# A change to a kernel

A Trainium2 kernel in raw Bass. Each change is traced through the code before it is run; then its result is given, and at the end why.

## The inputs

From the reference program:

~~~python
kernel_name = 'mk_gnn_preln_d4_gnn_r8_08e29d'
~~~

The reference program's inputs, by name, type and shape:

~~~text
x: float32 [12500, 16]
src: int32 [412500]
dst: int32 [412500]
edge_attr_16: float32 [412500, 16]
edge_type_8: int32 [412500]
edge_type_90: int32 [412500]
L0_gnn_W1: float32 [16, 96]
L0_gnn_a_src1: float32 [3, 32]
L0_gnn_a_dst1: float32 [3, 32]
L0_gnn_b1: float32 [96]
L0_gnn_W2: float32 [96, 32]
L0_gnn_a_src2: float32 [1, 32]
L0_gnn_a_dst2: float32 [1, 32]
L0_gnn_b2: float32 [32]
L0_gnn_Wf: float32 [32, 16]
L0_gnn_bf: float32 [16]
L1_gnn_W1: float32 [8, 16, 16]
L1_gnn_root1: float32 [16, 16]
L1_gnn_b1: float32 [16]
L1_gnn_W2: float32 [8, 16, 16]
L1_gnn_root2: float32 [16, 16]
L1_gnn_b2: float32 [16]
L2_gnn_W1: float32 [64, 32]
L2_gnn_b1: float32 [64]
L2_gnn_W2: float32 [16, 64]
L2_gnn_b2: float32 [16]
L3_gnn_Ws: float32 [16, 16]
L3_gnn_Wa: float32 [1, 48]
L3_gnn_weight: float32 [30, 16, 16]
L3_gnn_w_comp: float32 [90, 30]
~~~

## The kernel

This version passes the check below. Parts that the changes do not touch are left out, as marked.

~~~python
from contextlib import ExitStack
import numpy as np
import concourse.bass as bass
from concourse import mybir
F32 = mybir.dt.float32
BF16 = mybir.dt.bfloat16
F16 = mybir.dt.float16
F32R = mybir.dt.float32r
I16 = mybir.dt.int16
I32 = mybir.dt.int32
ALU = mybir.AluOpType
ACT = mybir.ActivationFunctionType
AX = mybir.AxisListType
P = 128
N, FD = 12500, 16
E = 412500
NT = -(-N // P)
NP = NT * P
J = 52
EP = 2 * J * -(-E // (P * 2 * J))
NCH = EP // J
# ... lines 22 to 32 left out
QC = 4
NQ = NPE // QC
# ... lines 35 to 50 left out
    def sb(self, name, shape, dt=F32):
        return self.stack.enter_context(self.nc.sbuf_tensor(f"{self.name}_{name}", shape, dt))
# ... lines 53 to 68 left out
class Order:
    def __init__(self, eng, sem, base=0):
        self.eng, self.sem, self.base, self.n = eng, sem, base, 0
    def step(self, ins):
        self.n += 1
        ins.then_inc(self.sem, 1)
    def link(self, ins):
        self.step(ins)
        self.eng.wait_ge(self.sem, self.base + self.n)
# ... lines 78 to 85 left out
def set_up(nc, a, g):
    with Stage(nc, "setup") as s:
# ... lines 88 to 94 left out
        stored, iotas, zeroed, zero_ready, ready, dve_o, pool_o = (
            s.sem(n) for n in ("stored", "iotas", "zeroed", "zero_ready", "ready", "dve", "pool"))
        n_zero = len(g.to_zero)
        with nc.Block() as block:
# ... lines 99 to 113 left out
            def _(pool):
                pool.iota(iota_n[:, :], pattern=[[P, NT]], base=0, channel_multiplier=1).then_inc(iotas, 1)
                pool.iota(iota_j[:, :], pattern=[[1, P]], base=0, channel_multiplier=0).then_inc(iotas, 1)
                pool.iota(iota_p[:, :], pattern=[[0, 1]], base=0, channel_multiplier=EP).then_inc(iotas, 1)
                pool.iota(g.first_row[:, :], pattern=[[0, 1]], base=0, channel_multiplier=EP).then_inc(iotas, 1)
                pool.iota(g.lane_i[:, :], pattern=[[0, 1]], base=0, channel_multiplier=1).then_inc(iotas, 1)
# ... lines 120 to 169 left out
        in_, word_ready, low_ready, high_ready, few_ready, eighth_ready, stored, dve_o = (
            s.sem(n) for n in ("in", "word_ready", "low_ready", "high_ready", "few_ready", "eighth_ready", "stored",
                               "dve"))
# ... lines 173 to 219 left out
        dve_o = s.sem("dve")
# ... lines 221 to 251 left out
def gather_nodes(pool, table, index, width, into, got):
    for t in range(NT):
        pool.indirect_dma_start(into[:, t, 0:width], None, table, rows(index[:, t:t + 1])).then_inc(got, 16)
def node_ranges(nc, g):
    n_rows = P * CSPLIT
    dst_rows = g.dst_d.rearrange("p (k c) -> (p k) c", k=CSPLIT)
    with Stage(nc, "ranges") as r:
        cnt, row_f, row_i = r.sb("cnt", [P, NT]), r.sb("rowf", [P, NT]), r.sb("rowi", [P, NT], I32)
        node_g, cnt_g, seen = r.sb("node", [P, GT]), r.sb("cntg", [P, GT]), r.sb("seen", [P, n_rows])
        with Stage(nc, "heads") as s:
            line, ones = s.sb("line", [1, n_rows]), s.sb("ones", [1, P])
            heads, heads_ps = s.sb("heads", [P, n_rows]), s.ps("headsp", [P, n_rows])
            in_, ones_ready, spread_, dve_o = s.sem("in"), s.sem("ones_ready"), s.sem("spread"), s.sem("dve")
# ... lines 265 to 298 left out
        with Stage(nc, "limits") as s:
            total, before, t = s.sb("total", [P, NT]), s.sb("before", [P, NT]), s.sb("t", [P, NT])
# ... lines 301 to 309 left out
            with nc.Block() as block:
# ... lines 311 to 333 left out
                def _(dve):
# ... lines 335 to 340 left out
                    dve.tensor_copy(t[:, :], total[:, :]).then_inc(totalled, 1)
# ... lines 342 to 397 left out
        dve_o, by_node_out = s.sem("dve"), s.sem("by_node_out")
# ... lines 399 to 402 left out
            first = s.sb("first", [P, node_table.shape[1]])
# ... lines 404 to 461 left out
                def turn(i, last=False):
                    for k in range(2):
                        pe.wait_ge(turned_sb[k], i + 2)
                        if k == 0 or not last:
                            turn_group(i + k, 1 - k)
                        pe.wait_ge(copied[k], i + 1)
                        if shares:
                            pe.wait_ge(first_copied[k], i + 1)
                        for t, n, at, c, w in pieces:
                            ins = pe.matmul(y_ps[k][n][:, at:at + w], turned[k][:, t * P:(t + 1) * P],
                                            weights[0:width, c:c + w], start=True, stop=True)
                        ins.then_inc(product[k], 1)
# ... lines 474 to 484 left out
                def turn(i, first=False):
                    for k in range(2):
                        act.wait_ge(turned_ps[k], i + 1)
                        act.wait_ge(product[k], i + 1)
                        for n in range(len(xt_ps)):
                            w = min(4, T - 4 * n) * P
                            last = act.copy(turned[k][:, n * 4 * P:n * 4 * P + w], xt_ps[n][0:width, 0:w])
                        last.then_inc(turned_sb[k], 1)
                        if shares and not (first and k == 0):
                            copy_first(i - 1 + k, 1 - k)
# ... lines 495 to 540 left out
def spread(nc, g, name, values, node_table, expand, width):
# ... lines 542 to 545 left out
        first = s.sb("first", [P, w_t])
# ... lines 547 to 553 left out
                def turn(i, first):
                    for k in range(2):
                        if not first:
                            dve.wait_ge(out[k], i * (16 * GT))
                        grp = bass.ds((i * 2 + k) * GT, GT)
                        dve.tensor_copy(row_g[k][:, :], g.start_row[:, grp])
                        dve.tensor_copy(vals[k][:, :, :], values[:, grp, :]).then_inc(staged[k], 1)
# ... lines 561 to 584 left out
def drain_some(pool, g, gathered, turn, cols, j, each=DRAIN):
# ... lines 586 to 591 left out
class EdgeBuffers:
# ... lines 593 to 595 left out
        self.index = [s.sb(f"index{k}", [P, J], I32) for k in range(2)]
# ... lines 597 to 603 left out
    def load(self, sp):
        self.stage.grant(sp)
        def turn(i, first):
            for k in range(2):
                if not first:
                    sp.wait_ge(self.gathered[k], i * (16 * self.cols))
                sp.dma_start(self.index[k][:, :], chunk(self.index_d, i, k)).then_inc(self.index_in[k], 16)
                sp.wait_ge(self.done[k], i + 1)
                for n, e in enumerate(self.extras):
                    sp.dma_start(self.extra[k][n][:, :, :], chunk(e, i, k)).then_inc(self.extra_in[k], 16)
# ... lines 614 to 652 left out
class SplitTable:
# ... lines 654 to 660 left out
    def split(self, dve, o):
# ... lines 662 to 670 left out
        dve.wait_ge(o.sem, o.base + o.n)
        for n in range(cut.pieces):
# ... lines 673 to 677 left out
            if n < cut.pieces - 1:
                dve.wait_ge(o.sem, o.base + o.n)
# ... lines 680 to 682 left out
class At:
    def __init__(self, turn, k):
        self.turn, self.k, self.c = turn, k, turn * 2 + k
    def next(self):
        return At(self.turn, 1) if self.k == 0 else At(self.turn + 1, 0)
    def prev(self):
        return At(self.turn, 0) if self.k == 1 else At(self.turn - 1, 1)
    def is_first(self):
        return isinstance(self.turn, int) and self.turn == 0
class Finder:
# ... lines 693 to 698 left out
        self.first_col, self.groups, self.halves = J - columns, columns // QC, columns // self.each
# ... lines 700 to 748 left out
    def take(self, dve, o, a, n, into, fresh=False):
# ... lines 750 to 762 left out
        dve.tensor_reduce(out, self.picked[:, :, :, :], AX.X, ALU.add).then_inc(self.taken, 1)
    def fetch(self, dve, o, a, n, into, first=False, last=False):
# ... lines 765 to 776 left out
    def all_taken(self, dve, a):
        dve.wait_ge(self.taken, a.c * self.halves + self.halves)
    def find(self, pe, a, n, first=False):
# ... lines 780 to 782 left out
        if not (first and n < self.slots):
            pe.wait_ge(self.taken, H + 1 - self.reuse(a, n, self.halves))
# ... lines 785 to 822 left out
def attention_pass(nc, g, name, heads, width, columns, sources, table, expand, sums_d, kinds=False, to_zero=(),
# ... lines 824 to 827 left out
    W = width + heads
    JG = J - columns
    with Stage(nc, name) as s:
        rows_t = [s.sb(f"rows{k}", [P, J, table.shape[1]]) for k in range(2)]
        index = [s.sb(f"index{k}", [P, J], I32) for k in range(2)]
# ... lines 833 to 852 left out
        dve_o, rows_used, done, dropped, raised = (s.sem(n) for n in ("dve", "rows_used", "done", "dropped", "raised"))
# ... lines 854 to 862 left out
        with nc.Block() as block:
            @block.sync
            def _(sp):
                def turn(a, fresh=False):
                    i, k = a.turn, a.k
                    if not fresh:
                        sp.wait_ge(gathered[k], i * (16 * JG))
                    sp.dma_start(index[k][:, :], chunk(g.src_id, i, k)).then_inc(index_in[k], 16)
                    f.load(sp, a, fresh)
                    if not fresh:
                        sp.wait_ge(done, a.c - 1)
                    sp.dma_start(keep_in[k][:, :], chunk(g.keep_d, i, k)).then_inc(edges_in[k], 16)
                    sp.dma_start(dst_in[k][:, :, :], chunk(by_edge(expand), i, k)).then_inc(edges_in[k], 16)
                    if kinds:
                        sp.dma_start(kind_in[k][:, :], chunk(g.type8_d, i, k)).then_inc(edges_in[k], 16)
# ... lines 878 to 901 left out
            def _(dve):
# ... lines 903 to 912 left out
                def spread(o, a):
                    i, k = a.turn, a.k
                    dve.wait_ge(edges_in[k], i * (16 * loads) + 16 * loads)
                    o.link(dve.tensor_copy(keep_ps, keep_in[k][:, :]))
                    for h in range(heads):
                        scan_sum(dve, dst_part[k][:, :, h], keep_ps, dst_in[k][:, :, h],
                                 dst_part[1 - k][:, J - 1, h:h + 1])
                    o.link(dve.tensor_scalar(penalty[:, :], keep_in[k][:, :], -1.0, BIG, ALU.add, ALU.mult))
# ... lines 921 to 986 left out
                def turn(o, a, fetches=True, first=False, last=False):
                    old = a.prev()
# ... lines 989 to 1012 left out
                base, per = o.n, 2 * (f.halves + 13 + (1 if kinds else 0) + (0 if head_w is None else 2))
# ... lines 1014 to 1050 left out
                def turn(a, stores=True, last=False):
                    f.build_low(act, a, 1)
                    if stores:
                        store(a.prev().prev())
                    early = f.halves // f.groups > 2
                    if early:
                        raise_(a.prev())
                    f.build_low(act, a, 2)
                    if not early:
                        raise_(a.prev())
                    f.build_rest(act, a, range(3, f.groups))
                    if not last:
                        f.build_low(act, a.next(), 0)
# ... lines 1064 to 1092 left out
        line_in, dve_o, scanned, line_out, before_in, cleared, own_in, mended, put, dropped, raised = (
            s.sem(n) for n in ("line_in", "dve", "scanned", "line_out", "before_in", "cleared", "own_in", "mended",
                               "put", "dropped", "raised"))
# ... lines 1096 to 1188 left out
def layer_norm(nc, g, name):
    with Stage(nc, name) as s:
        sq, total, mean, var, std = s.sb("sq", [P, NT, FD]), *(s.sb(n, [P, NT]) for n in ("tot", "mean", "var", "std"))
        dve_o, var_ready, root = s.sem("dve"), s.sem("var_ready"), s.sem("root")
        x, h = g.x[:, :, :], g.h[:, :, :]
        wide = [P, NT, FD]
        with nc.Block() as block:
            @block.vector
            def _(dve):
# ... lines 1198 to 1203 left out
                dve.tensor_scalar(var[:, :], total[:, :], 1.0 / FD, 1e-5, ALU.mult, ALU.add).then_inc(var_ready, 1)
# ... lines 1205 to 1212 left out
def attention_weights(nc, g, name, w, a_src, a_dst, into, rows_w, heads, width):
    hw = heads * width
    with Stage(nc, name) as s:
        both, prod = s.sb("both", [rows_w, 2, hw]), s.sb("prod", [rows_w, 2, hw])
        in_, dve_o = s.sem("in"), s.sem("dve")
# ... lines 1218 to 1232 left out
def finish_attention(nc, g, name, sums_d, table, bias, heads, width, into, counts=None, shared=False):
    hw = heads * width
    sw = hw + 2 * heads
    with Stage(nc, name) as s:
# ... lines 1237 to 1244 left out
        dve_o = s.sem("dve")
# ... lines 1246 to 1254 left out
        with nc.Block() as block:
# ... lines 1256 to 1272 left out
            def _(dve):
# ... lines 1274 to 1315 left out
                per = 24 if shared else 28
# ... lines 1317 to 1348 left out
        first, first_v = s.sb("first", [P, cols]), s.sb("firstv", [P, vw])
# ... lines 1350 to 1454 left out
def relation_pass(nc, g, name, table, index_d, sums_d, h, spread_w, expand=None):
    first = expand is not None
# ... lines 1457 to 1460 left out
    with Stage(nc, name) as s:
# ... lines 1462 to 1485 left out
        dve_o = s.sem("dve")
# ... lines 1487 to 1502 left out
        with nc.Block() as block:
            @block.sync
            def _(sp):
                b.stage.grant(sp)
                def turn(i, k, fresh):
                    if not fresh:
                        sp.wait_ge(b.gathered[k], i * (16 * JP))
                    sp.dma_start(b.index[k][:, :], chunk(b.index_d, i, k)).then_inc(b.index_in[k], 16)
                    if not fresh:
                        sp.wait_ge(low_built, i * (2 * NQ) + (k - 1) * NQ)
                    sp.dma_start(low[k][:, :], low_v[bass.ds(i * 2 + k, 1), JP * P:J * P].rearrange("o m -> (o m)")
                                 .partition_broadcast(P)).then_inc(low_in[k], 16)
                    if not fresh:
                        sp.wait_ge(b.done[k], i + 1)
                    for n, e in enumerate(b.extras):
                        sp.dma_start(b.extra[k][n][:, :, :], chunk(e, i, k)).then_inc(b.extra_in[k], 16)
# ... lines 1519 to 1527 left out
            def _(dve):
# ... lines 1529 to 1551 left out
                def weigh(o, G, k, q):
                    dve.wait_ge(dve_o, o.base + o.n)
# ... lines 1554 to 1573 left out
                def share(o, i, k):
                    if first:
# ... lines 1576 to 1581 left out
                        dve.tensor_reduce(norm[k][:, :], hot[k][:, :, :], AX.X, ALU.add).then_inc(norm_ready[k], 1)
# ... lines 1583 to 1627 left out
                def turn(o, i, begin=False):
                    for k in range(2):
                        for q in range(NQ):
                            step(o, i, k, q, begin)
                            old = not (begin and k == 0)
# ... lines 1633 to 1655 left out
                base, per = o.n, 2 * ((5 if first else 4) + NQ + 1)
# ... lines 1657 to 1700 left out
                def turn(i, begin=False):
                    for k in range(2):
                        for q in range(NQ):
                            step(i, k, q, begin)
                            if q == 1 and not (begin and k == 0):
                                count(i - 1 + k, 1 - k)
# ... lines 1707 to 1720 left out
            def _(act):
# ... lines 1722 to 1740 left out
                def turn(i, begin=False, end=False):
                    for k in range(2):
                        for q in range(NQ):
# ... lines 1744 to 1751 left out
                            if not (begin and at < 1):
                                copy_turned(i * (2 * NQ) + at - 1, at - 1, fresh=begin and at < 3)
                            if q == 4 and not (begin and k == 0):
                                b.store_chunk(act, acc, i - 1 + k, 1 - k)
                build_low(0, 0, 0, 0, fresh=True)
                turn(0, begin=True)
                with act.Fori(1, NCH // 2 - 1) as i:
# ... lines 1759 to 1766 left out
def reciprocal_counts(nc, g, name, counts, node_table):
    with Stage(nc, name) as s:
        dve_o, ready, out_ = s.sem("dve"), s.sem("ready"), s.sem("out")
        with nc.Block() as block:
            @block.vector
            def _(dve):
                o = Order(dve, dve_o)
# ... lines 1774 to 1782 left out
def finish_relation(nc, g, name, agg, root_part, bias, into, last):
    wide = [P, NT, FD]
    with Stage(nc, name) as s:
        exps, top, total, log = s.sb("exps", wide), *(s.sb(n, [P, NT]) for n in ("top", "total", "log"))
        dve_o, shifted, raised, summed, logged = (s.sem(n) for n in ("dve", "shifted", "raised", "summed", "logged"))
        with nc.Block() as block:
            @block.vector
            def _(dve):
                o = Order(dve, dve_o)
                v = agg[:, :, :]
                o.link(dve.tensor_tensor(v, v, g.has[:, :].unsqueeze(2).to_broadcast(wide), ALU.mult))
                o.link(dve.tensor_tensor(v, v, root_part[:, :, :], ALU.add))
                o.link(dve.tensor_tensor(v, v, bias.unsqueeze(1).to_broadcast(wide), ALU.add))
# ... lines 1796 to 1798 left out
                o.link(dve.tensor_reduce(top[:, :], v, AX.X, ALU.max))
                dve.tensor_tensor(v, v, top[:, :].unsqueeze(2).to_broadcast(wide), ALU.subtract).then_inc(shifted, 1)
                dve.wait_ge(raised, 1)
                dve.tensor_reduce(total[:, :], exps[:, :, :], AX.X, ALU.add).then_inc(summed, 1)
                dve.wait_ge(logged, 1)
                o.link(dve.tensor_tensor(v, v, log[:, :].unsqueeze(2).to_broadcast(wide), ALU.subtract))
                dve.tensor_tensor(g.x[:, :, :], g.x[:, :, :], v, ALU.add)
            @block.scalar
            def _(act):
                if last:
# ... lines 1809 to 1811 left out
                    act.activation(log[:, :], total[:, :], ACT.Ln).then_inc(logged, 1)
SS = 40
SC = J - SS
STEPS = 20
NQ13 = J // QC
# ... lines 1817 to 1822 stand in the diff
        low_i, low, bits = s.sb("lowi", [P, 1], I32), s.sb("low", [P, 1]), s.sb("bits", [P, 1], I32)
        power, under, over = s.sb("power", [P, 1]), s.sb("under", [P, 1]), s.sb("over", [P, 1])
        dve_o = s.sem("dve")
        with nc.Block() as block:
            @block.vector
            def _(dve):
                o = Order(dve, dve_o)
# ... lines 1830 to 1842 left out
def sheaf_pass(nc, g, name, w1, w2, b1, b2, values, table, expand, sums_d):
    F2, W = 2 * FD, FD + 1
    MW = FD + 2
    per_table = SC // NSUM
    with Stage(nc, name) as s:
        rows_t = [s.sb(f"rows{k}", [P, J, W]) for k in range(2)]
        index = [s.sb(f"index{k}", [P, J], I32) for k in range(2)]
        keep_in = [s.sb(f"keep{k}", [P, J]) for k in range(2)]
        src_in = [s.sb(f"src{k}", [P, SC]) for k in range(2)]
        dst_in = [s.sb(f"dst{k}", [P, J, W]) for k in range(2)]
        eighth_in, within_in = ([s.sb(f"{n}{k}", [P, SS]) for k in range(2)] for n in ("eighth", "within"))
        all_src = s.sb("allsrc", [P, SC * P], I16)
        same = [s.sb(f"same{k}", [P, SC, P], F32R) for k in range(2)]
        sums = [s.sb(f"sums{k}", [P, J, FD]) for k in range(2)]
        filled = [s.sb(f"filled{k}", [P, J, W]) for k in range(2)]
        ends = [s.sb(f"ends{k}", [P, J, F2]) for k in range(2)]
        v, prod, once = s.sb("v", [P, J, F2]), s.sb("prod", [P, J, F2]), s.sb("once", [P, J, F2])
        twice = s.sb("twice", [P, J, F2])
        dots, inv2 = s.sb("dots", [P, J, 2]), s.sb("inv2", [P, J, 2])
        pieces = [s.sb(f"piece{k}", [P, 2, J, MW], F32R) for k in range(2)]
        within_hot = s.sb("withinhot", [P, SS, E8])
        masked = [s.sb(f"masked{r}", [P, 2, 2, E8, FD], F32R) for r in range(4)]
        eighths, none = s.sb("eighths", [P, N8], F16), s.sb("none", [P, AB], BF16)
# ... lines 1866 to 1868 left out
        spare_f, place = s.sb("spare", [P, 1]), s.sb("place", [P, SC])
        offset = [s.sb(f"offset{k}", [P, SC]) for k in range(2)]
        to_row = [s.sb(f"torow{k}", [P, SC], I32) for k in range(2)]
        to_add = [s.sb(f"toadd{k}", [P, SC, MW]) for k in range(2)]
# ... lines 1873 to 1876 left out
        ends_ps, added_ps = turned_ps[:, 0:P], turned_ps[:, P:P + SC * MW].rearrange("p (j w) -> p j w", w=MW)
        hidden_ps, v_ps = s.ps("hiddenp", [P, QC * P]), s.ps("vp", [P, QC * F2])
        misc_ps = s.ps("miscp", [P, 512])
        keep_ps = [misc_ps[:, k * J:(k + 1) * J] for k in range(2)]
        dots_ps = misc_ps[:, 2 * J:4 * J].rearrange("p (j n) -> p j n", n=2)
        scale_ps = [misc_ps[:, (4 + 2 * k) * J:(6 + 2 * k) * J].rearrange("p (j n) -> p j n", n=2) for k in range(2)]
        (dve_o, ends_ready, ends_turned, ends_copied, hid_ready, hid_done, v_ready, v_used, squared, cut, shortened,
         same_ready, added, added_out, summed_dst, numbered, none_ready, hot_built, hot_cast, hot_used, masked_ready, closed,
         taken_out, block_turned, block_copied, out_stored) = (
            s.sem(n) for n in ("dve", "ends_ready", "ends_turned", "ends_copied", "hid_ready", "hid_done", "v_ready",
                               "v_used", "squared", "cut", "shortened", "same_ready", "added", "added_out",
# ... lines 1888 to 1903 left out
        with nc.Block() as block:
            @block.sync
            def _(sp):
                s.grant(sp)
                def turn(a, fresh=False):
                    i, k = a.turn, a.k
                    if not fresh:
                        sp.wait_ge(gathered[k], i * (16 * J))
                    sp.dma_start(index[k][:, :], chunk(g.src_id, i, k)).then_inc(index_in[k], 16)
                    if not fresh:
                        sp.wait_ge(same_ready, a.c - 1)
                    sp.dma_start(keep_in[k][:, :], chunk(g.keep_d, i, k)).then_inc(edges_in[k], 16)
                    sp.dma_start(src_in[k][:, :], chunk(g.src_fd, i, k)[:, SS:]).then_inc(edges_in[k], 16)
                    sp.dma_start(dst_in[k][:, :, :], chunk(by_edge(expand), i, k)).then_inc(edges_in[k], 16)
                turn(At(0, 0), fresh=True)
                turn(At(0, 1), fresh=True)
                with sp.Fori(1, NCH // 2) as i:
# ... lines 1921 to 1923 left out
                out = prod[:, :, :].rearrange("p j f -> p (j f)").rearrange("p (b w) -> p b w", w=P)
# ... lines 1925 to 1931 left out
            def _(pool):
# ... lines 1933 to 1937 left out
                def gather(a, j):
                    pool.indirect_dma_start(rows_t[a.k][:, j, :], None, table, rows(index[a.k][:, j:j + 1]))\
                        .then_inc(gathered[a.k], 16)
                def scatter(a, n, first=False):
# ... lines 1942 to 1955 left out
                def turn(gathers=None, scatters=None, first=False):
                    if gathers is not None:
                        ready_to_gather(gathers)
                    for j in range(J):
                        if gathers is not None and scatters is not None:
                            n = j * STEPS // J
                            if n > 0 and n > (j - 1) * STEPS // J:
                                pool.wait_ge(hot_used, scatters.c * SS + 2 * n)
# ... lines 1964 to 1971 stand in the diff
                    ready_to_gather(a, fresh=True)
                    for j in range(J):
# ... lines 1974 to 1976 left out
                turn(gathers=At(2, 0), scatters=At(0, 0), first=True)
                turn(gathers=At(2, 1), scatters=At(0, 1), first=True)
                with pool.Fori(2, NCH // 2 - 1) as i:
                    for k in range(2):
                        turn(gathers=At(i + 1, k), scatters=At(i - 1, k))
                for t in (NCH // 2 - 2, NCH // 2 - 1):
                    for k in range(2):
                        turn(scatters=At(t, k))
# ... lines 1985 to 1988 left out
            def _(dve):
                o = Order(dve, dve_o)
# ... lines 1991 to 1993 left out
                dve.memset(once[:, :, 0:2], 0.0)
                o.link(dve.tensor_copy(twice[:, :, 0:2], marks[:, :].unsqueeze(1).to_broadcast([P, J, 2])))
                for k in range(2):
                    dve.tensor_copy(pieces[k][:, 0, :, FD:], twice[:, :, 0:2])
                    dve.tensor_copy(pieces[k][:, 1, :, FD:], once[:, :, 0:2])
# ... lines 1999 to 2001 left out
                def halves(t):
                    return t[:, :, :].rearrange("p j (n c) -> p j n c", n=2)
                def wide(t):
                    return t.unsqueeze(3).to_broadcast([P, J, 2, FD])
# ... lines 2006 to 2013 left out
                def mask(a, n):
# ... lines 2015 to 2019 left out
                    for c in range(2):
                        j = 2 * n + c
                        last = dve.tensor_tensor(masked[(a.k * STEPS + n) % 4][:, :, c, :, :],
# ... lines 2023 to 2026 left out
                def fill(a, cs):
                    for c in cs:
                        last = scan_sum(dve, filled[a.k][:, :, c], keep_ps[a.k], dst_in[a.k][:, :, c],
                                        filled[1 - a.k][:, J - 1, c:c + 1])
                    return last
                def begin(o, a):
# ... lines 2033 to 2041 stand in the diff
                    dve.tensor_copy(scale_ps[k][:, :, 1], rows_t[k][:, :, FD])
                    o.link(dve.tensor_copy(ends[k][:, :, FD:F2], filled[k][:, :, 0:FD]))
                    dve.sem_inc(ends_ready, 1)
                def take_v(a, m):
                    dve.wait_ge(v_ready, a.c * NQ13 + m + 1)
                    dve.tensor_tensor(v[:, m * QC:(m + 1) * QC, :], v_ps[:, :].rearrange("p (c w) -> p c w", c=QC),
                                      b2.unsqueeze(1).to_broadcast([P, QC, F2]), ALU.add).then_inc(v_used, 1)
                def compare(o, a, js):
                    if js.start == 0:
                        dve.wait_ge(all_in, a.c * 16 + 16)
                        if not early(a, 2):
                            dve.wait_ge(added, a.c - 1)
# ... lines 2054 to 2056 left out
                    if js.stop == SC:
                        o.step(dve.tensor_scalar(offset[a.k][:, :], src_in[a.k][:, :], spare_f[:, :], None,
                                                 ALU.subtract))
                        o.link(last)
                        dve.sem_inc(same_ready, 1)
# ... lines 2062 to 2089 stand in the diff
                        dve.wait_ge(shortened, c * 2 + 1)
                        o.link(dve.tensor_tensor(twice[:, :, 0:FD], twice[:, :, 0:FD], pieces[k][:, 0, :, 0:FD],
                                                 ALU.subtract))
                        dve.sem_inc(cut, 1)
                def sum_by_dst(o, a, half):
                    i, k = a.turn, a.k
                    if half == 0 and not a.is_first():
                        dve.wait_ge(stored[k], i * 16)
                    for c in range(half * FD // 2, (half + 1) * FD // 2):
                        last = scan_sum(dve, sums[k][:, :, c], keep_ps[k], twice[:, :, FD + c],
                                        sums[1 - k][:, J - 1, c:c + 1])
                    if half == 1:
                        o.link(last)
                        dve.sem_inc(summed_dst, 1)
                def find_within(o, a):
                    dve.wait_ge(cuts_in[a.k], a.turn * 32 + 32)
                    if not early(a, 1):
                        dve.wait_ge(masked_ready, a.c * STEPS)
# ... lines 2108 to 2111 left out
                def find_places(o, a):
# ... lines 2113 to 2115 left out
                    o.link(dve.tensor_scalar(place[:, :], to_add[k][:, :, FD], limits[:, 0:1], None, ALU.is_lt))
                    o.link(dve.scalar_tensor_tensor(place[:, :], to_add[k][:, :, FD + 1], limits[:, 1:2], place[:, :],
                                                    ALU.is_lt, ALU.mult))
# ... lines 2119 to 2142 stand in the diff
                            build_hot(old, 0)
                        if moves and n >= STEPS - SC:
# ... lines 2145 to 2164 stand in the diff
                    last = dve.tensor_copy(total[:, n * AB:(n + 1) * AB], by_src_ps[n][:, 0:AB])
                last.then_inc(taken_out, 1)
            @block.tensor
            def _(pe):
# ... lines 2169 to 2171 left out
                def add_by_source(a, n):
                    pe.wait_ge(masked_ready, a.c * STEPS + n + 1)
                    for c in range(2):
                        j = 2 * n + c
                        pe.wait_ge(hot_cast, a.c * SS + j + 1)
                        for part in range(2):
                            stationary = masked[(a.k * STEPS + n) % 4][:, part, c, :, :].rearrange("p l f -> p (l f)")
# ... lines 2179 to 2201 left out
                def unhide(a, m, first=False):
# ... lines 2203 to 2206 left out
                    for c in range(QC):
                        last = pe.matmul(v_ps[:, c * F2:(c + 1) * F2],
                                         hidden[(a.k * NQ13 + m) % 2][:, c * P:(c + 1) * P], w2, start=True, stop=True)
                    last.then_inc(v_ready, 1)
                def add_alike(a, spun):
# ... lines 2212 to 2216 left out
                    for j in range(SC):
# ... lines 2218 to 2221 left out
                def turn(a, moves=True, adds=True, first=False, spun=None):
                    for n in range(STEPS):
                        if adds:
                            add_by_source(older(a), n)
                        if adds and n == 1:
                            add_alike(older(a), a.c if spun is None else spun)
                        if moves and 4 <= n < 4 + NQ13:
                            spin(a, n - 4, first)
                        if moves and 5 <= n < 5 + NQ13:
                            hide(a, n - 5, first)
                        if moves and 6 <= n < 6 + NQ13:
                            unhide(a, n - 6, first)
                turn(At(0, 0), adds=False, first=True)
                turn(At(0, 1), adds=False)
                turn(At(1, 0))
                turn(At(1, 1))
                with pe.Fori(2, NCH // 2) as i:
                    for k in range(2):
                        turn(At(i, k))
                for k in range(2):
                    turn(At(NCH // 2, k), moves=False, spun=NCH)
                for n in range(4):
                    last = pe.matmul(by_src_ps[n][:, 0:AB], none[:, 0:P], none[:, :], start=False, stop=True)
                last.then_inc(closed, 1)
                pe.wait_ge(taken_out, 1)
                pe.wait_ge(added_out, NCH)
                total = v[:, :, :].rearrange("p j f -> p (j f)")
                for b in range(blocks):
                    if b > 0:
                        pe.wait_ge(block_copied, b)
                    w = min(P, N8 - b * P)
                    pe.transpose(ends_ps[0:w, :], total[:, b * P:b * P + w], g.ident[:, :]).then_inc(block_turned, 1)
            @block.scalar
            def _(act):
# ... lines 2256 to 2274 left out
                def shorten(a, n):
                    act.wait_ge(cut, a.c * 2 + n + 1)
                    if n == 0 and not early(a, 2):
                        act.wait_ge(added, a.c - 1)
                    act.copy(pieces[a.k][:, n, :, 0:FD], twice[:, :, 0:FD]).then_inc(shortened, 1)
# ... lines 2280 to 2293 left out
                def turn(a, reflects=True, moves=True, adds=True, first=False):
                    old = a.prev()
                    for n in range(STEPS):
                        if adds and n < STEPS - 1:
                            cast(older(a), n + 1)
                        if reflects and n == STEPS - 1:
                            cast(old, 0)
                        if reflects and n == 0:
                            act.wait_ge(v_used, old.c * NQ13 + NQ13)
                            act.activation(once[:, :, :], v[:, :, :], ACT.Square).then_inc(squared, 1)
                        if adds and n == 1:
                            take_added(older(a))
                        if reflects and n == 2:
                            load_cuts(old)
                        if moves and n == 2:
                            load_all(a)
                        if moves and 4 <= n < 4 + NQ13:
# ... lines 2311 to 2319 stand in the diff
                turn(At(0, 0), reflects=False, adds=False, first=True)
                turn(At(0, 1), adds=False)
                turn(At(1, 0))
                turn(At(1, 1))
                with act.Fori(2, NCH // 2) as i:
                    for k in range(2):
                        turn(At(i, k))
                turn(At(NCH // 2, 0), moves=False)
                turn(At(NCH // 2, 1), moves=False, reflects=False)
                out = prod[:, :, :].rearrange("p j f -> p (j f)")
# ... lines 2330 to 2355 left out
def finish_sheaf(nc, g, name, agg, values):
    wide = [P, NT, FD]
    tables = [g.by_src_summed, *(t for ts in g.by_src for t in ts)]
    with Stage(nc, name) as s:
        parts = [s.sb(f"part{n}", wide) for n in range(len(tables))]
        in_ = [s.sem(f"in{n}") for n in range(len(tables))]
        dve_o, got = s.sem("dve"), s.sem("got")
        with nc.Block() as block:
# ... lines 2364 to 2371 left out
            def _(dve):
                o = Order(dve, dve_o)
                v, total = agg[:, :, :], parts[0][:, :, :]
                dve.wait_ge(in_[0], 16)
                for n in range(1, len(tables)):
                    dve.wait_ge(in_[n], 16)
                    o.link(dve.tensor_tensor(total, total, parts[n][:, :, :], ALU.add))
                dve.wait_ge(got, 16 * NT)
                o.link(dve.tensor_tensor(v, v, g.has[:, :].unsqueeze(2).to_broadcast(wide), ALU.mult))
                o.link(dve.tensor_tensor(v, v, total, ALU.add))
                o.link(dve.tensor_tensor(v, v, values[:, :, FD:].to_broadcast(wide), ALU.mult))
# ... lines 2383 to 2466 left out
        dve_o, w_split, placed = s.sem("dve"), s.sem("w_split"), s.sem("placed")
# ... lines 2468 to 2538 left out
    def look(self, pe, a, n, first=False):
# ... lines 2540 to 2564 left out
def typed_attention_pass(nc, g, name, columns, sources, table, expand, types, attr, attr_w, src_w, sums_d):
    W = FD + 1
    JG = J - columns
    with Stage(nc, name) as s:
# ... lines 2569 to 2571 left out
        index = [s.sb(f"index{k}", [P, J], I32) for k in range(2)]
# ... lines 2573 to 2582 left out
        dve_o, cleared, rows_used, done = (s.sem(n) for n in ("dve", "cleared", "rows_used", "done"))
# ... lines 2584 to 2587 left out
        with nc.Block() as block:
            @block.sync
            def _(sp):
                def turn(a, fresh=False):
                    i, k = a.turn, a.k
                    if not fresh:
                        sp.wait_ge(gathered[k], i * (16 * JG))
                    sp.dma_start(index[k][:, :], chunk(g.idx90_d, i, k)).then_inc(index_in[k], 16)
                    f.load(sp, a, fresh)
                    if not fresh:
                        sp.wait_ge(done, a.c - 1)
                    sp.dma_start(keep_in[k][:, :], chunk(g.keep_d, i, k)).then_inc(edges_in[k], 16)
                    sp.dma_start(dst_in[k][:, :], chunk(by_edge(expand), i, k).rearrange("p j o -> p (j o)"))\
                        .then_inc(edges_in[k], 16)
                    sp.dma_start(attr_in[k][:, :, :], chunk(attr, i, k)).then_inc(edges_in[k], 16)
# ... lines 2603 to 2626 left out
            def _(dve):
# ... lines 2628 to 2635 left out
                def begin(o, a):
                    i, k = a.turn, a.k
                    dve.wait_ge(edges_in[k], i * 48 + 48)
                    o.link(dve.tensor_copy(keep_ps, keep_in[k][:, :]))
                    o.link(scan_sum(dve, dst_part[k][:, :], keep_ps, dst_in[k][:, :], dst_part[1 - k][:, J - 1:J]))
# ... lines 2641 to 2653 left out
                def scale(o, a):
                    i, k = a.turn, a.k
                    dve.wait_ge(gathered[k], i * (16 * JG) + 16 * JG)
                    dve.wait_ge(f.applied, a.c * f.halves + f.halves)
# ... lines 2658 to 2673 left out
                def turn(o, a, fetches=True, first=False, last=False):
                    old = a.prev()
# ... lines 2676 to 2700 left out
                base, per = o.n, 2 * (2 * f.halves + 11)
# ... lines 2702 to 2713 left out
                def turn(a, first=False):
                    for n in range(f.halves):
                        f.find(pe, a, n, first)
                        if n > 0:
                            f.look(pe, a, n - 1, first)
                        elif not first:
                            f.look(pe, a.prev(), last_step)
# ... lines 2721 to 2731 left out
                def turn(a, stores=True, last=False):
                    f.build_low(act, a, 1)
                    if stores:
                        store(a.prev().prev())
                    f.build_rest(act, a, range(2, f.groups))
                    if not last:
                        f.build_low(act, a.next(), 0)
# ... lines 2739 to 2752 left out
        dve_o, ready, out_ = s.sem("dve"), s.sem("ready"), s.sem("out")
# ... lines 2754 to 2767 left out
        dve_o = s.sem("dve")
# ... lines 2769 to 2837 left out
def relation_layers(nc, a, g):
    with Stage(nc, "rgcn") as s:
        wide = R8 * FD + FD
# ... lines 2841 to 2914 left out
    sb = w.sb
# ... lines 2916 to 2995 left out
~~~

## The check

Each version is built for the chip and then run in the instruction-level simulator with its race detector on. The run must end, and the outputs must be finite and agree with the reference within bounds. A version can fail by a data race, a semaphore race, a deadlock, NaN or inf, wrong values, a read of memory that it has not written, or a refusal by the build. The simulator fills memory that was never written with NaN and refuses most reads of bytes that still belong to an earlier tile. The race detector takes semaphore waits and drains, with what follows from them, as order. Queue order serves between TensorE's matmuls and transposes, except in the row-tile case below; on another engine it does not order a compute instruction's write after an earlier compute instruction's read, whatever the distance. It also counts as data races, when nothing orders them, two engines on one PSUM bank and 32-partition quadrant, reads included; two matmuls from different row tiles of one tiling mode into one bank and quadrant; and two Pool instructions in which different Q7 cores both read or both write the same 16 partitions, the cores being counted from each operand's start partition. A wait on an engine's compute instruction covers its earlier compute instructions. Most reads of SBUF or PSUM bytes last written under another tensor's name are refused, padding included.

## Change 1, to the kernel above

~~~diff
--- before.py
+++ after.py
@@ -1817,6 +1817,9 @@
 E8 = 8
 N8 = NP // E8
 AB = N8 // 4
+REFLECT_AT = (1, 2, 4, 5, 6, 7, 8, 9, 10, 11, 14)
+SUM_AT, SHORTEN_AT = (12, 13), (12, 15)
+SCATTER_AT = [7 + n * ((J - 8) // (SC - 1)) for n in range(SC)]
 assert SS == 2 * STEPS and SC % NSUM == 0 and AB <= 512
 def first_marks(nc, g, name, marks, limits):
     with Stage(nc, name) as s:
@@ -1964,8 +1967,8 @@
                                 pool.sem_inc(g.gate, 1)
                         if gathers is not None:
                             gather(gathers, j)
-                        if scatters is not None and j % 4 == 3 and j < 4 * SC:
-                            scatter(scatters, j // 4, first)
+                        if scatters is not None and j in SCATTER_AT:
+                            scatter(scatters, SCATTER_AT.index(j), first)
                 pool.iota(ends[0][:, :, :].rearrange("p j f -> p (j f)").bitcast(I32)[:, 0:N8], pattern=[[1, N8]],
                           base=0, channel_multiplier=0).then_inc(numbered, 1)
                 for a in (At(0, 0), At(0, 1)):
@@ -2033,9 +2036,10 @@
                     dve.wait_ge(edges_in[a.k], a.turn * 48 + 48)
                     o.link(dve.tensor_copy(keep_ps[a.k], keep_in[a.k][:, :]))
                     fill(a, range(0, 9))
-                def spread(o, a):
+                def fill_rest(o, a):
+                    o.link(fill(a, range(9, W)))
+                def hand_over(o, a):
                     i, k = a.turn, a.k
-                    o.link(fill(a, range(9, W)))
                     dve.wait_ge(gathered[k], i * (16 * J) + 16 * J)
                     dve.tensor_copy(ends[k][:, :, 0:FD], rows_t[k][:, :, 0:FD])
                     dve.tensor_copy(scale_ps[k][:, :, 0], filled[k][:, :, FD])
@@ -2062,28 +2066,28 @@
                 def reflect(o, a, part):
                     c, k = a.c, a.k
                     e = ends[k]
-                    if part == 1:
+                    if part == 0:
                         dve.wait_ge(squared, c + 1)
                         o.step(dve.tensor_reduce(inv2[:, :, :], halves(once), AX.X, ALU.add))
+                    elif part == 1:
                         o.link(dve.tensor_tensor(prod[:, :, :], v[:, :, :], e[:, :, :], ALU.mult))
                         o.link(dve.tensor_scalar(inv2[:, :, :], inv2[:, :, :], 0.5, 0.5e-24, ALU.mult, ALU.max))
                         o.step(dve.reciprocal(inv2[:, :, :], inv2[:, :, :]))
-                    elif part == 2:
+                    elif part in (2, 6):
                         o.link(dve.tensor_reduce(dots[:, :, :], halves(prod), AX.X, ALU.add))
                         o.link(dve.tensor_tensor(dots_ps, dots[:, :, :], inv2[:, :, :], ALU.mult))
+                    elif part in (3, 7):
                         o.link(dve.tensor_tensor(halves(prod), halves(v), wide(dots_ps), ALU.mult))
-                    elif part == 3:
+                    elif part == 4:
                         o.link(dve.tensor_tensor(once[:, :, :], e[:, :, :], prod[:, :, :], ALU.subtract))
+                    elif part == 5:
                         dve.tensor_tensor(prod[:, :, 0:FD], v[:, :, 0:FD], once[:, :, FD:F2], ALU.mult)
                         o.link(dve.tensor_tensor(prod[:, :, FD:F2], v[:, :, FD:F2], once[:, :, 0:FD], ALU.mult))
-                    elif part == 4:
-                        o.link(dve.tensor_reduce(dots[:, :, :], halves(prod), AX.X, ALU.add))
-                        o.link(dve.tensor_tensor(dots_ps, dots[:, :, :], inv2[:, :, :], ALU.mult))
-                        o.link(dve.tensor_tensor(halves(prod), halves(v), wide(dots_ps), ALU.mult))
-                    elif part == 5:
+                    elif part == 8:
                         dve.tensor_tensor(twice[:, :, 0:FD], once[:, :, FD:F2], prod[:, :, 0:FD], ALU.subtract)
                         o.link(dve.tensor_tensor(twice[:, :, FD:F2], once[:, :, 0:FD], prod[:, :, FD:F2],
                                                  ALU.subtract))
+                    elif part == 9:
                         o.link(dve.tensor_tensor(halves(twice), halves(twice), wide(scale_ps[k]), ALU.mult))
                         dve.sem_inc(cut, 1)
                     else:
@@ -2119,24 +2123,24 @@
                     o.link(dve.tensor_tensor(place[:, :], place[:, :], offset[k][:, :], ALU.mult))
                     dve.tensor_scalar(to_row[k][:, :], place[:, :], spare_f[:, :], None, ALU.add)\
                         .then_inc(placed[k], 1)
-                def turn(o, a, moves=True, reflects=True, adds=True):
+                def turn(o, a, moves=True, reflects=True, adds=True, nexts=True):
                     old = a.prev()
                     for n in range(STEPS):
                         if adds and n < STEPS - 1:
                             mask(older(a), n + 1)
                             build_hot(older(a), n + 1)
-                        if moves and n == 0:
-                            begin(o, a)
-                        if moves and n == 1:
-                            spread(o, a)
                         if adds and n == 3:
                             find_places(o, older(a))
-                        if reflects and 2 <= n <= 6:
-                            reflect(o, old, n - 1)
-                        if reflects and n == 8:
-                            reflect(o, old, 6)
-                        if reflects and 9 <= n <= 10:
-                            sum_by_dst(o, old, n - 9)
+                        if reflects and n in REFLECT_AT:
+                            reflect(o, old, REFLECT_AT.index(n))
+                        if reflects and n in SUM_AT:
+                            sum_by_dst(o, old, SUM_AT.index(n))
+                        if nexts and n == STEPS - 5:
+                            begin(o, a.next())
+                        if nexts and n == STEPS - 4:
+                            fill_rest(o, a.next())
+                        if nexts and n == STEPS - 3:
+                            hand_over(o, a.next())
                         if reflects and n == STEPS - 1:
                             find_within(o, old)
                             mask(old, 0)
@@ -2145,20 +2149,25 @@
                             compare(o, a, range(n - STEPS + SC, n - STEPS + SC + 1))
                         if moves and 7 <= n < 7 + NQ13:
                             take_v(a, n - 7)
+                begin(o, At(0, 0))
+                fill_rest(o, At(0, 0))
+                hand_over(o, At(0, 0))
                 turn(o, At(0, 0), reflects=False, adds=False)
                 turn(o, At(0, 1), adds=False)
                 turn(o, At(1, 0))
                 half = o.n
                 turn(o, At(1, 1))
                 base, per = o.n, 2 * (o.n - half)
-                with dve.Fori(2, NCH // 2) as i:
+                with dve.Fori(2, NCH // 2 - 1) as i:
                     o = Order(dve, dve_o, (i - 2) * per + base)
                     for k in range(2):
                         turn(o, At(i, k))
                     assert o.n == per, (o.n, per)
-                o = Order(dve, dve_o, (NCH // 2 - 2) * per + base)
-                turn(o, At(NCH // 2, 0), moves=False)
-                turn(o, At(NCH // 2, 1), moves=False, reflects=False)
+                o = Order(dve, dve_o, (NCH // 2 - 3) * per + base)
+                turn(o, At(NCH // 2 - 1, 0))
+                turn(o, At(NCH // 2 - 1, 1), nexts=False)
+                turn(o, At(NCH // 2, 0), moves=False, nexts=False)
+                turn(o, At(NCH // 2, 1), moves=False, reflects=False, nexts=False)
                 dve.wait_ge(closed, 1)
                 total = v[:, :, :].rearrange("p j f -> p (j f)")
                 for n in range(4):
@@ -2311,9 +2320,9 @@
                             take_ends(a, n - 4, first)
                         if moves and 5 <= n < 5 + NQ13:
                             bend(a, n - 5, first)
-                        if reflects and n in (6, 8):
-                            shorten(old, (n - 6) // 2)
-                        if reflects and n == 11:
+                        if reflects and n in SHORTEN_AT:
+                            shorten(old, SHORTEN_AT.index(n))
+                        if reflects and n == SUM_AT[1] + 1:
                             act.wait_ge(summed_dst, old.c + 1)
                             act.dma_start(chunk(acc, old.turn, old.k), sums[old.k][:, :, :])\
                                 .then_inc(stored[old.k], 16)
~~~

### Trace

1. Hunks in order.
 - Constants: REFLECT_AT (11 entries), SUM_AT, SHORTEN_AT, SCATTER_AT.
 - Pool `turn`: scatter positions; `to_row`, `to_add`.
 - `spread` is split into `fill_rest` and `hand_over`: `filled`, `ends`, `scale_ps`, `ends_ready`.
 - `reflect` goes from six parts to eleven: `v`, `once`, `prod`, `dots`, `inv2`, `twice`, `cut`.
 - DVE `turn`: reflect and sums come later in the step loop; `begin`, `fill_rest` and `hand_over` now serve `a.next()` at n = 15, 16, 17; a `nexts` flag is added.
 - DVE driver: a prologue for At(0, 0), a loop one trip shorter, and a longer tail.
 - ACT `turn`: `shorten` at n = 12 and 15, the store of `sums` at n = 14.

2. Constants. J = 52, SC = 12, STEPS = 20 and NQ13 = 13. EP is 104 * 31 = 3224, so NCH = 62 and NCH // 2 = 31. The spacing in SCATTER_AT is (52 - 8) // 11 = 4, so it runs 7, 11, ..., 51. That is twelve entries, all below 52, so all twelve scatters are still issued.

3. Can the later scatters block the gathers? In the pool turn, `gather(gathers, j)` precedes the scatter at the same j, so gather 51 is issued before scatter 51. Gathers of chunk c ride with scatters of chunk c - 4. `find_places(o, older(a))` for chunk c - 4 runs in DVE turn c - 2, at n = 3, while `hand_over` of chunk c runs in DVE turn c - 1. The dependency points backwards, and no cycle shows in the printed lines.

4. `begin(o, a.next())` at n = 15 waits `edges_in`. Its DMAs wait `same_ready` at c - 1, which is the comparison of chunk c - 2, finished at the end of DVE turn c - 2. The wait comes in turn c - 1, so it can be met. `begin` then writes `keep_ps[a.next().k]`, the slot of `old`. Its last reader is `sum_by_dst(o, old, 1)` at n = 13, closed by `o.link(last)`.

5. `hand_over` at n = 17 writes `ends[k]` and `scale_ps[k]` in the slot of `old`. DVE's last read of `ends[old.k]` is part 4 at n = 6, and of `scale_ps` part 9 at n = 11, both linked. TensorE's read of `ends` for `old` precedes the `v_ready` that `take_v(old, 12)` waited for in the previous turn. These moves are ordered.

6. Order counters. Prologue links count in `o.n` before `half`. `half` is taken after turn(1, 0), and turn(1, 1) runs with the same flags. The loop runs i = 2 to 29, 28 trips, and the tail base uses `NCH // 2 - 3` = 28 trips. The assertion and the base agree.

7. ACT against DVE. `cut` first rises in part 9 at n = 11; `shorten(old, 0)` at n = 12 waits for it; part 10 at n = 14 waits `shortened`; `shorten(old, 1)` at n = 15 waits the second `cut`. The sums' store at n = 14 waits `summed_dst`, raised at n = 13. Does ACT reach n = 12 before DVE needs it? ACT's `bend(a, 7)` needs TensorE's `hide` at its n = 12, behind `unhide(a, 5)`. The wait lines of `unhide` are left out, but even a wait for `take_v(a, 4)` would be met at DVE n = 11. No cycle appears.

8. Small operands of `reflect`. Part 0 only steps, and the first link of part 1 follows, covering `inv2` before it is scaled in place. The reciprocal steps, and the reduction's link in part 2 covers it before `inv2` is read. `dots_ps` is linked in part 2 before part 3, and in part 6 before part 7.

9. The single buffer `v`: who writes and who reads it across n? `v, prod, once = s.sb("v", [P, J, F2]), ...` allocates one, not two. Readers for `old`: Square on ACT (awaited in part 0), part 1 at n = 2, part 3 at n = 5, part 5 at n = 7, and part 7 at n = 9 through `halves(v)`. The writer for the current chunk `a` is `take_v(a, n - 7)` under `if moves and 7 <= n < 7 + NQ13`, an unchanged line. Before the change the last read of `v` was old part 4 at n = 5, ahead of every write.

10. First trip with both: turn(At(0, 1), adds=False), old = At(0, 0).
 - n = 7: part 5 reads `v` and links; then `take_v(a, 0)` overwrites `v[:, 0:4, :]`. Part 5 itself is safe.
 - n = 8: part 6 links twice, which also covers `take_v(a, 0)`. Next comes `compare(o, a, range(0, 1))`, then `take_v(a, 1)`: it waits `v_ready` at 62-chunk index 1 * 13 + 2 = 15 and writes `v[:, 4:8, :]`, incrementing `v_used`.
 - n = 9: `adds` is false, so there is no mask or build. Part 7 is issued at once: `o.link(dve.tensor_tensor(halves(prod), halves(v), wide(dots_ps), ALU.mult))`.
 It reads all 52 columns of `v`. Columns 0 to 7 already belong to chunk 1, or are being written with it.

11. Is the write of columns 4 to 7 at least ordered before this read? The link's wait comes after the part 7 instruction, not before it. The `v_ready` wait precedes the write, and DVE waits on nothing between `take_v(a, 1)` and part 7. The links of part 6 were taken earlier, so they do not cover it. The Trainium skill's VectorE page says the drain between DVE instructions does not make a same-engine read after a write safe. The check takes only waits and drains as order outside TensorE. This is therefore an unordered write and read of `v[:, 4:8, :]`, on every schedule, since both instructions are adjacent on DVE's queue.

12. The values are wrong as well. For columns 0 to 7 of every chunk up to the last, the second reflection multiplies chunk c's dot products with chunk c + 1's `v`, so `prod` and then `twice` are finite but false. This affects `sums` and `pieces`, and would appear only when outputs are compared. In a middle trip, `mask(older(a), 10)` and `build_hot` stand before part 7. Their waits are left out, but the first trip does not have them.

13. Remaining places. Part 8 writes `twice` at n = 10, after the old chunk's second `shorten` in the previous turn; the closing wait, if in `mask` or `find_within`, is partly left out and nothing rests on it. No new buffer is added, so space does not change.

14. Weighing. Moving part 7 to n = 9 places its read of `v` after two overwrites by `take_v`. The unordered pair is met in the second DVE turn, during the run; the wrong numbers would be seen only in the comparison at the end. A data race on `v` is expected first, with wrong values as the next possibility should the detector accept queue order for this pair.

Verdict before the run: it fails with a data race (chance of passing: 3 in 100).

### Result

The version failed with a data race.

~~~text
RaceCondition: Single-core race (core 0)
READ(sheaf_e_v) without proper synchronization with prior op WRITE(sheaf_e_v) which is DVE instruction #19948, but this READ is only synchronized with DVE instructions through #19946.
Prior Instruction I-20545 : DVE TensorTensor wait:S[sheaf_e_v_ready]>=15 out=[dt.float32@sheaf_e_v_set+128:[[1664, 128], [1, 128]]] in=[dt.float32@sheaf_e_vp_set:[[128, 128], [1, 128]], dt.float32@sheaf_b2_set:[[32, 128], [0, 4], [1, 32]]] op=AluOpType.add  update:S[sheaf_e_v_used]++1
Current Instruction I-20546 : DVE TensorTensor out=[dt.float32@sheaf_e_prod_set:[[1664, 128], [1, 1664]]] in=[dt.float32@sheaf_e_v_set:[[1664, 128], [1, 1664]], dt.float32@sheaf_e_miscp_set+104:[[512, 128], [1, 104], [0, 16]]] op=AluOpType.mult  update:S[sheaf_e_dve]++1
~~~

## Trying a fix

Step 11 found this. I-20545 is `take_v(At(0, 1), 1)`, DVE #19948, waiting `v_ready` 15; I-20546 is part 7 at n = 9. DVE is synchronized only through #19946. The `v` readers must all finish before `take_v` starts at n = 7.

~~~diff
--- before.py
+++ after.py
@@ -1818,5 +1818,5 @@
 N8 = NP // E8
 AB = N8 // 4
-REFLECT_AT = (1, 2, 4, 5, 6, 7, 8, 9, 10, 11, 14)
+REFLECT_AT = (0, 1, 2, 3, 4, 5, 6, 7, 10, 11, 14)
 SUM_AT, SHORTEN_AT = (12, 13), (12, 15)
 SCATTER_AT = [7 + n * ((J - 8) // (SC - 1)) for n in range(SC)]
~~~

Part 7 now runs at n = 7 and its link waits before `take_v(a, 0)`, so no later write of `v` precedes a read. Counts and space stay the same. The new risk is part 0 waiting `squared` at n = 0; ACT needs only the old `v_used` and likely the cast of the hot already built. A hidden fault in the moved `hand_over` or scatters weighs more. Chance of passing: 83 in 100.

The patched version passed the check.

The pass confirms that ending the reads of `v` at n = 7, ahead of `take_v(a, 0)`, cures the race in the simulator; the patched version was not run on a chip. It gives up the later places of parts 0 to 7 and the gap at n = 3, and `squared` is awaited one step sooner. "must all finish" holds only while `v` is one buffer. The forecast's `cast` wait was a guess at left-out lines.

## Why change 1 failed

The deciding rule, stated by the check and the Trainium skill's VectorE page, is that DVE queue order does not make a read after a write safe. In the passing kernel the same `take_v` lines were protected by the linked last read of `v`, old part 4 at n = 5, before the first refill at n = 7. A chip would be harmed too, since columns 0 to 3 already belong to the next chunk whatever the ordering, and columns 4 to 7 do once their write lands (not run).

The trace in hindsight. Steps 9 to 11 decided it. Two steps are false in their words. Step 1 says that `reflect` comes later in the step loop, but the wait for `squared` and the reduction into `inv2` move earlier, from n = 2 to n = 1, and the rest of part 1 stays at n = 2. The other is step 13, "the old chunk's second `shorten` in the previous turn". That `shorten(old, 1)` runs at n = 15 of the same turn, after part 8 at n = 10; the one in the previous turn belongs to the chunk before old. Step 3 rests on the left-out definition of `older`, step 5 on the left-out `spin`, and step 7 on left-out waits. For step 13 the wait that closes the previous turn's second `shorten` is printed: part 0 waits for `squared`, which ACT raises at n = 0 of this turn, after that `shorten` in its own order. The pass of the patched version settles those doubts for the simulator. Step 12's wrong values were not seen in a run; the patched version does not have them, because part 7 reads `v` before the first refill.

To carry over. When steps of a software pipeline are moved later in a turn, list for each single-buffered tile the last read of the old chunk and the first write of the next by step number, and check that the read still comes first, with a wait that covers it before the write, or that the buffer alternates.
